# A change to a kernel

A Trainium2 kernel in raw Bass. Each change is traced through the code before it is run; then its result is given, and at the end why.

## The inputs

From the reference program:

~~~python
kernel_name = 'mk_xattn_seq_d1_seqx_r4_994c63'
~~~

The reference program's inputs, by name, type and shape:

~~~text
x: float32 [4, 1024, 256]
ctx_1024: float32 [4, 154, 256]
L0_xattn_W_qkv: float32 [256, 768]
L0_xattn_W_self_out: float32 [256, 256]
L0_xattn_W_q: float32 [256, 256]
L0_xattn_W_kv: float32 [256, 512]
L0_xattn_W_cross_out: float32 [256, 256]
L0_xattn_W1: float32 [256, 1024]
L0_xattn_b1: float32 [1024]
L0_xattn_W2: float32 [1024, 256]
L0_xattn_b2: float32 [256]
L0_xattn_ln1_scale: float32 [256]
L0_xattn_ln1_bias: float32 [256]
L0_xattn_ln2_scale: float32 [256]
L0_xattn_ln2_bias: float32 [256]
L0_xattn_ln3_scale: float32 [256]
L0_xattn_ln3_bias: float32 [256]
~~~

## The kernel

This version passes the check below. Parts that the changes do not touch are left out, as marked.

~~~python
from contextlib import ExitStack
import concourse.bass as bass
from concourse import mybir
ALU = mybir.AluOpType
ACT = mybir.ActivationFunctionType
AX = mybir.AxisListType
F32 = mybir.dt.float32
BF16 = mybir.dt.bfloat16
F32R = mybir.dt.float32r
P = 128
EPS = 1e-6
MASKED = -1e30
# ... lines 13 to 16 left out
):
    B, L, D = x.shape
    LX = ctx_in.shape[1]
    F = w1.shape[1]
    H, DK = 16, 16
    SCALE = float(DK) ** -0.5
    KC = D // P
    FC = F // P
    HF = 512
    TT = HF // P
    NV = DK + 1
    KPX = LX // 2
    NPART = 3
# ... lines 30 to 34 left out
    MROWS = P - NPART
# ... lines 36 to 47 left out
    max_rows = dram("max_rows", (2, NPART, 32, P), BF16)
# ... lines 49 to 52 left out
    with ExitStack() as ctx:
        def sb(name, shape, dt=F32):
            return ctx.enter_context(nc.sbuf_tensor(name, shape, dt))
        def sem(name):
            return ctx.enter_context(nc.semaphore(name))
        bank = ctx.enter_context(nc.psum_tensor("bank", [P, 8, HF], F32))
# ... lines 59 to 63 left out
        with ExitStack() as early:
            def sb_early(name, shape):
                return early.enter_context(nc.sbuf_tensor(name, shape, F32R))
# ... lines 67 to 80 left out
        zeros = sb("zeros", [32, P])
# ... lines 82 to 99 left out
        nm = sb("nm", [32, 2, NPART, P], BF16)
        nmf = sb("nmf", [32, P])
        nmr = sb("nmr", [32, P])
# ... lines 103 to 106 left out
        with ExitStack() as room:
            def sb_room(name, shape, dt=F32):
                return room.enter_context(nc.sbuf_tensor(name, shape, dt))
# ... lines 110 to 114 left out
            q_st, k_st = [q for q, _ in stacks], [k for _, k in stacks]
# ... lines 116 to 122 left out
            vstx = sb_room("vstx", [KPX, 2, H, NV])
# ... lines 124 to 127 left out
        nxT_hi, nxT_lo = sb("nxT_hi", [P, 2, KC, HF], F32R), sb("nxT_lo", [P, 2, KC, HF], F32R)
# ... lines 129 to 133 left out
        w_high_a, w_low_a, w_ordered = sem("w_high_a"), sem("w_low_a"), sem("w_ordered")
# ... lines 135 to 159 left out
        A, C, E = Dense("A", False, 4), Dense("C", True, 2), Dense("E", True, 0)
        x1_stored = [sem(f"x1_stored{i}") for i in range(2)]
        v_ready, v_evac = sem("v_ready"), sem("v_evac")
        v_stored = [sem(f"v_stored{i}") for i in range(2)]
# ... lines 164 to 174 left out
        class Attention:
            def __init__(self, n, causal, kp, nkb, qp, kp_dram, v_dram, out_dram, s_banks, acc, m_banks):
# ... lines 177 to 199 left out
                for x in self.steps:
                    first, upto = upto * self.MT // whole, upto + x[3]
                    self.beside.append(range(first, upto * self.MT // whole))
                self.M0 = (len(self.beside[0]) + 1) // 2
                self.last = [max(s for s in range(self.NS) if self.steps[s][0] == hf) for hf in range(2)]
# ... lines 205 to 209 left out
                self.m_free = sem(f"{n}_m_free")
# ... lines 211 to 214 left out
                self.nm_hi = sem(f"{n}_nm_hi")
                self.nmr_done = sem(f"{n}_nmr_done")
                self.nm_mid = sem(f"{n}_nm_mid")
                self.nm_ready = sem(f"{n}_nm_ready")
                self.rows_out = [sem(f"{n}_rows_out{i}") for i in range(2)]
                self.rows_in = [sem(f"{n}_rows_in{i}") for i in range(2)]
# ... lines 221 to 228 left out
            def tile_use(self, v, n):
                if isinstance(v, int) and v == 0:
                    return n
                return (self.MT + 1) * v + n - (n < self.M0)
            def turn_use(self, v):
# ... lines 234 to 242 stand in the diff
        def order_heads(copy, dst, src, c, done):
            for k in range(KC):
                (copy)(
                    dst[:, k, P * c:P * c + P].rearrange("p (g d i) -> p g d i", g=2, d=DK),
                    src[:, k, P * c:P * c + P].rearrange("p (i g d) -> p g d i", g=2, d=DK)).then_inc(done, 1)
        def keys_of(a, w):
            return k_st[w][:, :, :].rearrange("p i t -> p (i t)")[:, 0:4 * a.nk].rearrange("p (i t) -> p i t", i=4)
        def fill_stacks(eng, w, filled):
            for st, value in ((q_st[w], 0.0), (k_st[w], ONES_BF2)):
# ... lines 252 to 263 left out
        def _(sp):
            def load_x(ph, src, b, hf):
                sp.dma_start(xt[:, hf], tokens(src, b, hf)).then_inc(ph.x_in[hf], 16)
            def load_ctx(b):
                sp.dma_start(cx[:, :, :], one(ctx_in, b).rearrange("b (k p) d -> p (b k) d", p=KPX)).then_inc(cx_in, 16)
            for s in range(4):
                sp.sem_inc(A.parts_stored[s], 16)
            for s in range(2):
                sp.sem_inc(v_stored[s], 16)
                sp.sem_inc(px_stored[s], 16)
            sp.sem_inc(vx_stored, 16)
# ... lines 275 to 285 stand in the diff
                        sp.wait_ge(A.parts_ready, 10 * b + 4 * hf + s + 1)
                        sp.dma_start(one(dst, 2 * b + s % 2).rearrange("u s p t -> p (u s) t")[:, :, HF * hf:HF * hf + HF],
                                     parts[:, s]).then_inc(A.parts_stored[s], 16)
# ... lines 289 to 294 stand in the diff
                for c in range(2):
                    sp.wait_ge(A.parts_ready, 10 * b + 8 + c + 1)
                    sp.dma_start(one(kx_parts, 2 * b + c).rearrange("u s p t -> p (u s) t"),
                                 partsx[:, c]).then_inc(px_stored[c], 16)
# ... lines 299 to 306 stand in the diff
                    for r, first, count in RUNS[side] if side in sides else ():
                        rows = one(src, u).rearrange("u s (g d i) t -> (u s) g d (i t)", g=2, d=DK)[:, w % 2]
                        rows = rows[first:first + count] if side == "k" else rows[first:first + 1].to_broadcast([count, DK, 4 * n])
                        sp.dma_start(st[w][DK * r:DK * (r + count), :, :].rearrange("p i t -> p (i t)")[:, 0:4 * n],
                                     rows).then_inc(a.stack_in[w], 16)
            def load_values(a, v0, b):
                c = v0 % 4 // 2
# ... lines 314 to 325 stand in the diff
                sp.wait_ge(v_stored[s], 16 + 16 * B)
# ... lines 327 to 339 stand in the diff
                        sp.wait_ge(a.oC_ready[hf], 1 + u + 1)
                        sp.dma_start(one(a.out_dram, u).rearrange("u p t -> p (u t)")[:, HF * hf:HF * hf + HF],
                                     oC[:, hf]).then_inc(a.oC_stored[hf], 16)
                def window(v0, b):
                    v = v0 + 4 * b
                    if v0 + 3 < 4 * B:
                        if v0:
# ... lines 347 to 353 stand in the diff
                    if v0 and v0 % 2 == 0:
                        store(v0 - 1, b)
# ... lines 356 to 362 stand in the diff
                        window(w, b)
                for hf in range(2):
                    sp.wait_ge(a.oC_stored[hf], 16 + 16 * 2)
                then()
# ... lines 367 to 371 left out
            def load_dense(ph, src, cdram, b, hf):
                load_x(ph, src, b, hf)
# ... lines 374 to 378 left out
            attention(SA, first_c)
            for s in range(2):
                sp.sem_inc(C.parts_stored[s], 16)
                sp.sem_inc(x1_stored[s], 16)
            for v in range(3):
                load_stacks(XA, v, 0, "k")
            def sums_c(b, hf, more):
                sp.wait_ge(C.xn_done, 2 + 2 * (2 * b + hf) + 2)
                sp.dma_start(tokens(x1_dram, b, hf), xn[:, hf]).then_inc(x1_stored[hf], 16)
                if more:
                    load_dense(C, x, self_ctx, b + 1, hf)
            def parts_c(b, hf):
                for c in range(2):
                    sp.wait_ge(C.parts_ready, 2 * (2 * b + hf) + c + 1)
                    sp.dma_start(one(qx_parts, 2 * b + c).rearrange("u s p t -> p (u s) t")[:, :, HF * hf:HF * hf + HF],
                                 parts[:, c]).then_inc(C.parts_stored[c], 16)
# ... lines 395 to 403 left out
            for s in range(2):
                sp.wait_ge(C.parts_stored[s], 16 + 16 * 2)
# ... lines 406 to 409 left out
            for s in range(2):
                sp.wait_ge(C.parts_stored[s], 16 + 16 * 2 * B)
# ... lines 412 to 415 left out
            def first_e():
                for hf in range(2):
                    load_x(E, x1_dram, 0, hf)
# ... lines 419 to 421 left out
            attention(XA, first_e)
            def store_e(b, left):
                for hf in range(2):
# ... lines 425 to 430 left out
                    if left:
                        load_x(E, x1_dram, b + 1, hf)
# ... lines 433 to 441 left out
        def _(pe):
            def transposes(ph, n, hf, b0):
                pe.wait_ge(ph.nx_ready, n + 1)
                for k in range(KC):
                    for t in range(TT):
                        last = pe.transpose(bank[:, b0 + k, P * t:P * t + P], nx[:, hf, t, P * k:P * k + P], ident[:, :])
                    last.then_inc(ph.tp_ready, 1)
            def project(dst, w, cols, src):
# ... lines 450 to 457 stand in the diff
                return last
            def max_tile(a, v0, b, n, ring):
                v, w = v0 + 4 * b, v0 % 4
                blocks, k0, keys, _ = a.tiles[n]
                use, m = a.tile_use(v, n), a.m_banks[a.tile_use(v0, n) % ring]
                if n == 0:
                    pe.wait_ge(a.stack_in[w], 16 * 2 * NPART * (v0 // 4 + b + 1))
                    if v0 == 3 and a is SA:
                        pe.wait_ge(st_filled, 6)
                if v0 or n >= ring:
                    pe.wait_ge(a.m_free, use - ring + 1)
                for j, (i, qb) in enumerate(divmod(x, 8) for x in blocks):
                    masked = a.causal and k0 + keys == P * (qb + 1)
                    last = pe.matmul(bank[:, m, keys * j:keys * j + keys], q_st[w][0:MROWS, i, P * qb:P * qb + P],
                                     keys_of(a, w)[0:MROWS, i, k0:k0 + keys], start=True, stop=not masked)
                    if masked:
                        last = pe.matmul(bank[:, m, keys * j + keys - P:keys * j + keys], ident_bf[:, :], causal_bf[:, :],
                                         start=False, stop=True)
                last.then_inc(a.m_ready, 1)
            def turn(a, v0, b, ring):
                v, par = v0 + 4 * b, v0 % 2
                use, m = a.turn_use(v0) + 4 * b * (a.MT + 1), a.m_banks[a.turn_use(v0) % ring]
                if a.causal:
                    pe.wait_ge(a.mxc_ready, v + 1)
                pe.wait_ge(a.m_free, use - (min(a.M0, ring - 1) if v0 < 4 * B - 1 else 0))
                src = mxc[:, par] if a.causal else mx[:, par, 0]
                pe.transpose(bank[0:32, m, 0:P], src, ident[:, :]).then_inc(a.m_ready, 1)
            def first_tiles(a, tiles, ring):
                for v, n in tiles:
                    max_tile(a, v, 0, n, ring)
                    if v == 1 and n == a.M0 - 1:
# ... lines 489 to 505 stand in the diff
                        pe.wait_ge(cxT_ready, b + 1)
                    if hf == 0 or more:
                        pe.wait_ge(A.nxT_ready, KC * n + KC)
                        transposes(A, n + 1, 1 - hf, 0)
# ... lines 510 to 521 stand in the diff
                        for k in range(KC):
                            for kb in range(2):
# ... lines 524 to 543 stand in the diff
            with pe.Fori(0, B - 2) as b:
# ... lines 545 to 552 stand in the diff
                    v, w = v0 + 4 * b, v0 % 4
                    hf, kb, lo, n = a.steps[s]
                    m = a.s_banks[(4 * (a.NS * v0 + s) + i) % a.SB]
                    if s == 0 and i == 0:
                        pe.wait_ge(a.rows_in[v0 % 2], 16 * (v0 // 2 + 2 * b + 1))
                    pe.wait_ge(a.exp_done, 4 * (a.NS * v + s) + i + 1)
                    pe.matmul(bank[0:a.kp, m, 0:n], keys_of(a, w)[:, i, a.kp * kb:a.kp * kb + a.kp],
                              q_st[w][:, i, lo:lo + n], start=True, stop=True).then_inc(a.st_ready, 1)
                def weigh(v0, b, s):
                    v, w = v0 + 4 * b, v0 % 4
                    hf, kb, lo, n = a.steps[s]
                    if s == 0 and w % 2 == 0:
                        pe.wait_ge(a.v_in[w // 2], 16 * (v0 // 4 + b + 1))
                    if kb == 0:
# ... lines 567 to 571 left out
                    for i in range(4):
                        pt = (4 * (a.NS * v0 + s) + i) % NPT
                        col = 8 * NV * kb + NV * (2 * i + w % 2)
                        last = pe.matmul(bank[32 * i:32 * i + 32, a.acc[hf % a.AB], lo - HF * hf:lo - HF * hf + n],
                                         v_cur[w // 2][0:a.kp, col:col + 32],
                                         probs[0:a.kp, pt, 0:n], start=(kb == 0), stop=(s == a.last[hf]))
                    last.then_inc(a.pv_done, 1)
# ... lines 579 to 592 left out
                pe.wait_ge(a.m_free, 2 * a.MT + 1)
                sequence(pe, a, slot)
            pe.wait_ge(v_evac, 2 + 5 * B)
            pe.wait_ge(A.rest_ready, 10 + 10 * B)
            attention(SA)
            def out_project(ph, w, b, hf):
                n = 2 * b + hf
                pe.wait_ge(ph.x_in[hf], 32 * b + 32)
                for i in range(2):
                    pe.wait_ge(ph.xn_done, 2 + 2 * n + i - 1)
                    for t in range(2 * i, 2 * i + 2):
                        for k in range(KC):
                            last = pe.matmul(bank[:, i, D * (t % 2):D * (t % 2) + D], cT[:, hf, k, P * t:P * t + P], w[:, k, :],
# ... lines 606 to 628 left out
            def out_project_e(b, hf):
                n = 2 * b + hf
                pe.wait_ge(c_lo, n + 1)
                for i in range(2):
                    pe.wait_ge(E.xn_done, 2 + 2 * n + i - 1)
                    for t in range(2 * i, 2 * i + 2):
                        last = product(bank[:, i, D * (t % 2):D * (t % 2) + D],
# ... lines 636 to 638 left out
            def dense_e(b, more):
                for hf in range(2):
# ... lines 641 to 652 left out
                    for i in range(2):
                        pe.wait_ge(y_done, 2 + 2 * n + i - 1)
                        for t in range(2 * i, 2 * i + 2):
                            last = product(bank[:, 6 + i, D * (t % 2):D * (t % 2) + D],
                                           [(hT_hi[:, f, P * t:P * t + P], hT_lo[:, f, P * t:P * t + P], w2_hi[:, f, :], w2_lo[:, f, :])
                                            for f in range(FC)])
                        last.then_inc(f_ready, 1)
                        if i == 0 and (hf == 0 or more):
                            transposes(E, n + 1, 1 - hf, 2)
            pe.wait_ge(XA.acc_free, 2 + 2 * 4 * B)
            pe.wait_ge(XA.exp_done, XA.SB + 4 * 4 * B * XA.NS)
# ... lines 664 to 670 left out
        def _(act):
# ... lines 672 to 679 left out
            for dst, src in ((wso_sb, w_self_out), (wq_sb, w_q), (wco_sb, w_cross_out)):
                act.dma_start(dst[:, :, :], src.rearrange("(k p) n -> p k n", p=P)).then_inc(w_late, 16)
            act.sem_inc(v_evac, 2)
            act.sem_inc(h_evac, 2)
            act.sem_inc(SA.exp_done, SA.SB)
            act.sem_inc(XA.exp_done, XA.SB)
            def scaled(ph, i, n, hf, b0):
                for k in range(KC):
                    act.wait_ge(ph.tp_ready, 2 * n + k + 1)
                    act.activation(nxT[:, hf, k, :], bank[:, b0 + k, :], ACT.Identity, bias=lnb_sb[:, i, k:k + 1],
# ... lines 690 to 692 left out
            def high(ph, use, dst, src):
                act.wait_ge(ph.p_ready, use + 1)
                act.copy(dst, src).then_inc(ph.hi_ready, 1)
            def middle(ph, prime, use, dst, src):
                act.wait_ge(ph.rest_ready, prime + use + 1)
                act.copy(dst, src).then_inc(ph.mid_done, 1)
            def values_a(b, hf, i):
# ... lines 700 to 706 stand in the diff
                act.copy(nxT_hi[:, hf, k, :], nxT[:, hf, k, :]).then_inc(nxT_high_a, 1)
            def dense_a(b, more):
                for hf in range(2):
                    n = 2 * b + hf
                    ahead = hf == 0 or more
                    for s in range(4):
                        act.wait_ge(A.parts_stored[s], 16 * n + 16)
                        high(A, 10 * b + 4 * hf + s, parts[:, s, 0, :], bank[:, 2 + s % 2, :])
                        if s == 0 and ahead:
                            scaled(A, 0, n + 1, 1 - hf, 0)
                        if s:
# ... lines 718 to 723 stand in the diff
                    middle(A, 10, 10 * b + 4 * hf + 3, parts[:, 3, 1, :], rest[:, 3])
# ... lines 725 to 733 stand in the diff
                for c in range(2):
                    middle(A, 10, 10 * b + 8 + c, partsx[:, c, 1, :], restx[:, c])
# ... lines 736 to 742 stand in the diff
            for k in range(KC):
                act.copy(wv_hi[:, k, :], wqkv_sb[:, k, 2 * D:3 * D]).then_inc(w_high_a, 1)
            scaled(A, 0, 0, 0, 0)
            for k in range(KC):
                tokens_high(0, 0, k)
            for c in range(2):
                order_heads(act.copy, wkx_hi, wkv_sb, c, w_high_a)
            for k in range(KC):
                act.copy(wvx_hi[:, k, :], wkv_sb[:, k, D:2 * D]).then_inc(w_high_a, 1)
            with act.Fori(0, B - 1) as b:
                dense_a(b, True)
            dense_a(B - 1, False)
            for dst, src in ((w1_sb, w1), (w2_sb, w2)):
                act.dma_start(dst[:, :, :], src.rearrange("(k p) n -> p k n", p=P)).then_inc(w_ffn, 16)
            def attention(a):
                def slot(q, b):
# ... lines 759 to 764 left out
                    act.wait_ge(a.pv_done, step + 1)
                    for i in range(4):
                        act.wait_ge(a.st_ready, 4 * step + i + 1)
                        use = 4 * (a.NS * v0 + s) + i
# ... lines 769 to 774 stand in the diff
                    n = 2 * b + hf
                    scaled(C, 1, n, hf, 2)
                    for c in range(2):
                        act.wait_ge(C.parts_stored[c], 16 * n + 16)
                        high(C, 2 * n + c, parts[:, c, 0, :], bank[:, 4 + c, :])
                    for c in range(2):
                        middle(C, 2, 2 * n + c, parts[:, c, 1, :], rest[:, c])
            attention(XA)
            def context_high(b, hf):
                act.wait_ge(c_in[hf], 16 * b + 16)
                act.copy(cT_hi[:, hf], cT[:, hf]).then_inc(c_hi, 1)
            def scaled_e(n, hf):
                scaled(E, 2, n, hf, 2)
                for k in range(KC):
                    act.wait_ge(E.nxT_ready, 2 * n + k + 1)
                    act.copy(nxT_hi[:, hf, k, :], nxT[:, hf, k, :]).then_inc(nxT_high, 1)
            def dense_e(b, more):
                for hf in range(2):
                    n = 2 * b + hf
                    for f in range(FC):
                        act.wait_ge(h_ready, FC * n + f + 1)
                        act.wait_ge(h_lo, FC * n + f + 1)
                        act.activation(hT[:, f % HRING, :], bank[:, 4 + f % 2, :], ACT.Relu, bias=b1_sb[:, f:f + 1]).then_inc(h_evac, 1)
                        if f == 1 and (hf == 0 or more):
                            context_high(b + hf, 1 - hf)
                    if hf == 0 or more:
# ... lines 801 to 807 left out
        def _(dve):
            fill_stacks(dve, 0, ones_ok)
            dve.memset(vst[:, :, :, :, DK:NV].rearrange("p a t h e -> p (a t h) e"), 1.0).then_inc(ones_ok, 1)
            dve.memset(vstx[:, :, :, DK:NV].rearrange("p k h e -> p (k h) e"), 1.0).then_inc(ones_ok, 1)
# ... lines 812 to 822 left out
            def moments(ph, src, n, hf):
                for t in range(TT):
                    last = dve.bn_stats(stats[:, hf, t, :], src[:, hf, t, :])
                last.then_inc(ph.stat_done, 1)
                dve.wait_ge(ph.stat_done, n + 1)
                dve.sem_inc(ph.stat_seen, 1)
                for t in range(TT):
                    last = dve.bn_aggr(mv[:, hf, t, :], stats[:, hf, t, :])
                last.then_inc(ph.var_ready, 1)
            def normalize(ph, src, n, hf):
                dve.wait_ge(ph.rstd_ready, n + 1)
                for t in range(TT):
                    last = dve.tensor_scalar(nx[:, hf, t, :], src[:, hf, t, :], mv[:, hf, t, 0:1], rstd[:, hf, t:t + 1],
                                             ALU.subtract, ALU.mult)
                last.then_inc(ph.nx_ready, 1)
            def split(ph, use, dst, src, hi):
                dve.wait_ge(ph.hi_ready, use + 1)
                dve.tensor_tensor(dst, src, hi, ALU.subtract).then_inc(ph.rest_ready, 1)
            def max_tile(a, v0, b, n, ring):
                v, par = v0 + 4 * b, v0 % 2
                blocks, _, keys, part = a.tiles[n]
                use, m = a.tile_use(v, n), a.m_banks[a.tile_use(v0, n) % ring]
                dve.wait_ge(a.m_ready, use + 1)
                dve.tensor_reduce(mx[:, par, part, blocks.start:blocks[-1] + 1:blocks.step],
                                  bank[:, m, 0:len(blocks) * keys].rearrange("p (q k) -> p q k", k=keys), AX.X, ALU.max
                                  ).then_inc(a.m_free, 1)
                if a.causal and n == a.MT - 1:
                    dve.wait_ge(a.m_free, use + 1)
                    dve.tensor_tensor(mxc[:, par], mx[:, par, 0], mx[:, par, 1], ALU.max).then_inc(a.mxc_ready, 1)
            def negate(a, v0, b, ring):
                v = v0 + 4 * b
                use, m = a.turn_use(v0) + 4 * b * (a.MT + 1), a.m_banks[a.turn_use(v0) % ring]
                if v0:
                    dve.wait_ge(a.nm_ready, v)
                dve.wait_ge(a.m_ready, use + 1)
                dve.tensor_scalar(nmf[:, :], bank[0:32, m, 0:P], -1.0, None, ALU.mult).then_inc(a.m_free, 1)
            def first_tiles(a, tiles, ring):
                for v, n in tiles:
                    max_tile(a, v, 0, n, ring)
                    if v == 1 and n == a.M0 - 1:
                        negate(a, 0, 0, ring)
            def moments_a(b, hf):
                dve.wait_ge(A.x_in[hf], 16 * b + 16)
                moments(A, xt, 2 * b + hf, hf)
            def tokens_low(n, hf, k):
                dve.wait_ge(nxT_high_a, KC * n + k + 1)
                dve.tensor_tensor(nxT_lo[:, hf, k, :], nxT[:, hf, k, :], nxT_hi[:, hf, k, :].bitcast(F32),
                                  ALU.subtract).then_inc(nxT_low_a, 1)
# ... lines 871 to 893 stand in the diff
                moments_a(0, hf)
                normalize(A, xt, hf, hf)
            for k in range(KC):
# ... lines 897 to 904 stand in the diff
                    dve.wait_ge(a.oN_done, 2 + 2 * v + hf - 1)
                    dve.wait_ge(a.pv_done, PROBS_STEPS + a.NS * v + a.last[hf] + 1)
                    dve.transpose(oT[:, hf].rearrange("p c d -> p (c d)"), bank[:, a.acc[hf % a.AB], :]).then_inc(a.acc_free, 1)
                def invert(v0, b, hf):
                    n = 2 * (v0 + 4 * b) + hf
                    dve.wait_ge(a.acc_free, 2 + n + 1)
                    dve.reciprocal(rs[:, hf, :], oT[:, hf, :, DK]).then_inc(a.rs_done, 1)
# ... lines 912 to 916 left out
                def slot(q, b):
# ... lines 918 to 920 left out
                    if a is XA and v0 == 4 * B - 2 and s in (1, 2):
# ... lines 922 to 928 left out
                    for hf in range(2):
                        v1, s1 = divmod(q - LAG, a.NS)
                        if 0 <= v1 < 4 * B and s1 == a.last[hf]:
                            turn_sums(v1, b, hf)
                        v1, s1 = divmod(q - TAIL, a.NS)
                        if v1 >= 0 and v1 % 2 and s1 == a.last[hf]:
# ... lines 935 to 944 left out
            def weights_split(w, hi, lo, n):
                dve.tensor_copy(hi[:, :, :], w[:, :, :]).then_inc(w_high, 1)
                dve.wait_ge(w_high, n)
                dve.tensor_tensor(lo[:, :, :], w[:, :, :], hi[:, :, :].bitcast(F32), ALU.subtract).then_inc(w_low, 1)
            attention(SA)
            def residual(ph, b, hf, per=16):
                n = 2 * b + hf
                dve.wait_ge(ph.x_in[hf], per * b + per)
                for i in range(2):
                    dve.wait_ge(ph.o_ready, 2 * n + i + 1)
                    dve.tensor_tensor(xn[:, hf, 2 * i:2 * i + 2, :], xt[:, hf, 2 * i:2 * i + 2, :],
                                      bank[:, i, :].rearrange("p (t d) -> p t d", t=2), ALU.add).then_inc(ph.xn_done, 1)
# ... lines 957 to 985 left out
            def scaled_low(n, hf):
                for k in range(KC):
                    dve.wait_ge(nxT_high, 2 * n + k + 1)
                    dve.tensor_tensor(nxT_lo[:, hf, k, :], nxT[:, hf, k, :], nxT_hi[:, hf, k, :].bitcast(F32),
                                      ALU.subtract).then_inc(nxT_low, 1)
# ... lines 991 to 993 left out
            def dense_e(b, more):
                for hf in range(2):
# ... lines 996 to 1006 left out
                    for i in range(2):
                        dve.wait_ge(f_ready, 2 * n + i + 1)
                        dve.tensor_tensor(xn[:, hf, 2 * i:2 * i + 2, :], xt[:, hf, 2 * i:2 * i + 2, :],
                                          bank[:, 6 + i, :].rearrange("p (t d) -> p t d", t=2), ALU.add).then_inc(y_done, 1)
            for hf in range(2):
                dve.wait_ge(XA.oC_stored[hf], 16 + 16 * 2 * B)
# ... lines 1013 to 1020 left out
        def _(pool):
# ... lines 1022 to 1028 left out
            pool.memset(zeros[:, :], 0.0).then_inc(pool_const, 1)
# ... lines 1030 to 1035 left out
            def deviation(ph, n, hf):
                pool.wait_ge(ph.var_ready, n + 1)
                pool.tensor_tensor(veps[:, hf, :], mv[:, hf, :, 1], eps_sb[:, :], ALU.add).then_inc(ph.eps_done, 1)
                pool.wait_ge(ph.eps_done, n + 1)
                pool.tensor_tensor(rstd[:, hf, :], veps[:, hf, :], minus_half[:, :], ALU.pow).then_inc(ph.rstd_ready, 1)
# ... lines 1041 to 1052 stand in the diff
                pool.wait_ge(w_high_a, use + 1)
                pool.tensor_tensor(lo, raw, hi.bitcast(F32), ALU.subtract).then_inc(w_low_a, 1)
            def heads_low(lo, raw, hi, c, use):
                for k in range(KC):
                    weights_low(lo[:, k, P * c:P * c + P].rearrange("p (g d i) -> p g d i", g=2, d=DK),
                                raw[:, k, P * c:P * c + P].rearrange("p (i g d) -> p g d i", g=2, d=DK),
                                hi[:, k, P * c:P * c + P].rearrange("p (g d i) -> p g d i", g=2, d=DK), use + k)
# ... lines 1060 to 1063 left out
            for k in range(KC):
                weights_low(wv_lo[:, k, :], wqkv_sb[:, k, 2 * D:3 * D], wv_hi[:, k, :], KC * 4 + k)
            for c in range(2):
                heads_low(wkx_lo, wkv_sb, wkx_hi, c, KC * (5 + c))
            for k in range(KC):
                weights_low(wvx_lo[:, k, :], wkv_sb[:, k, D:2 * D], wvx_hi[:, k, :], KC * 7 + k)
            pool.wait_ge(w_low_a, KC * 8)
            fill_stacks(pool, 2, st_filled)
            pool.wait_ge(st_filled, 4)
            with pool.Fori(0, B - 1) as b:
                dense_a(b, True)
            dense_a(B - 1, False)
            pool.wait_ge(A.parts_ready, 10 * B)
            pool.wait_ge(v_evac, 2 + 5 * B)
# ... lines 1078 to 1082 left out
            for a in (SA, XA):
                pool.sem_inc(a.oN_done, 2)
            def attention(a):
                def mask(v0, b, s):
                    for p in range(2):
                        use = 4 * (a.NS * v0 + s) + 2 * p
                        pool.wait_ge(a.exp_done, a.SB + use + 2 + 4 * b * 4 * a.NS)
                        pool.sem_inc(a.exp_seen, 1)
# ... lines 1091 to 1108 stand in the diff
                        pool.wait_ge(a.oC_ready[hf], 1 + u)
                    pool.wait_ge(a.rs_done, 2 * v + hf + 1)
                    pool.tensor_tensor(oN[:, hf, :, DK * g:DK * g + DK], oT[:, hf, :, 0:DK],
                                       rs[:, hf, :].unsqueeze(2).to_broadcast([P, 16, DK]), ALU.mult).then_inc(a.oN_done, 1)
                def slot(q, b):
                    v0, s = q // a.NS, q % a.NS
                    for hf in range(2):
                        v1, s1 = divmod(q - LAG, a.NS)
                        if 0 <= v1 < 4 * B and s1 == a.last[hf]:
                            divide(v1, b, hf)
# ... lines 1119 to 1126 stand in the diff
                for hf in range(2):
                    n = 2 * b + hf
                    if more:
                        deviation(C, n + 2, hf)
# ... lines 1131 to 1137 left out
            attention(XA)
            pool.wait_ge(w_late, 16 * 4)
            def ahead_e(n, hf):
                deviation(E, n, hf)
                pool.wait_ge(E.xn_done, 2 + 2 * n + 2)
                pool.tensor_tensor(xt[:, hf], xn[:, hf], b2_sb[:, :].unsqueeze(1).to_broadcast([P, TT, D]),
                                   ALU.add).then_inc(xb_ready, 1)
            def dense_e(b, more):
                for hf in range(2):
                    n = 2 * b + hf
                    for f in range(FC):
                        pool.wait_ge(h_hi, FC * n + f + 1)
                        pool.tensor_tensor(hT_lo[:, f, :], hT[:, f % HRING, :], hT_hi[:, f, :].bitcast(F32), ALU.subtract).then_inc(h_lo, 1)
                    if hf == 0 or more:
# ... lines 1152 to 1177 left out
~~~

## The check

Each version is built for the chip and then run in the instruction-level simulator with its race detector on. The run must end, and the outputs must be finite and agree with the reference within bounds. A version can fail by a data race, a semaphore race, a deadlock, NaN or inf, wrong values, a read of memory that it has not written, or a refusal by the build. The simulator fills memory that was never written with NaN and refuses most reads of bytes that still belong to an earlier tile.

## Change 1, to the kernel above

~~~diff
--- before.py
+++ after.py
@@ -234,9 +234,11 @@
                 return (self.MT + 1) * (v + 1) - 1 + self.M0 * (v < 4 * B - 1)
         SA = Attention("S", True, P, L // P, q_parts, k_parts, v_aug, self_ctx, [0, 1, 2], [3], [4, 5, 6, 7])
         XA = Attention("X", False, KPX, 2, qx_parts, kx_parts, vx_aug, cross_ctx, [0, 1, 2, 3], [4], [5, 6, 7])
-        EARLY_BANKS = 2
-        early_slots = [[], [], []] + [
-            [(x // SA.MT, x % SA.MT) for x in range(2 * SA.MT * i // 21, 2 * SA.MT * (i + 1) // 21)] for i in range(21)]
+        EARLY_BANKS, EARLY_SLOTS, EARLY_FROM = 3, 12, 6
+        n_slots = 4 * EARLY_SLOTS - EARLY_FROM
+        early_slots = [[]] * EARLY_FROM + [
+            [(x // SA.MT, x % SA.MT) for x in range(2 * SA.MT * i // n_slots, 2 * SA.MT * (i + 1) // n_slots)]
+            for i in range(n_slots)]
         LAG = 2
         TAIL = LAG + 1
         PROBS_STEPS = NPT // 4
@@ -275,11 +277,7 @@
             for hf in range(2):
                 load_x(A, x, 0, hf)
             load_ctx(0)
-            def store_a(b, more):
-                if more:
-                    for hf in range(2):
-                        sp.wait_ge(A.nx_ready, 2 * b + hf + 1)
-                        load_x(A, x, b + 1, hf)
+            def store_a(b, more, ahead, then=None):
                 for hf in range(2):
                     for s in range(4):
                         dst = (q_parts, k_parts)[s // 2]
@@ -289,6 +287,11 @@
                     sp.wait_ge(v_evac, 2 + 5 * b + 2 * hf + 2)
                     sp.dma_start(tokens(v_aug, b, hf),
                                  vst[:, hf].rearrange("p t h e -> p t (h e)")).then_inc(v_stored[hf], 16)
+                    if ahead:
+                        sp.wait_ge(A.nx_ready, 2 * b + 2 + hf + 1)
+                        load_x(A, x, b + 2, hf)
+                    if then and hf == 0:
+                        then()
                 if more:
                     sp.wait_ge(ctp_ready, b + 1)
                     load_ctx(b + 1)
@@ -299,8 +302,11 @@
                 sp.wait_ge(v_evac, 2 + 5 * b + 5)
                 sp.dma_start(one(vx_aug, b).rearrange("b (k p) e -> p (b k) e", p=KPX),
                              vstx[:, :].rearrange("p k h e -> p k (h e)")).then_inc(vx_stored, 16)
+            for hf in range(2):
+                sp.wait_ge(A.nx_ready, hf + 1)
+                load_x(A, x, 1, hf)
             with sp.Fori(0, B - 2) as b:
-                store_a(b, True)
+                store_a(b, True, True)
             def load_stacks(a, v0, b, sides="qk"):
                 w, u = v0 % 4, v0 // 2 + 2 * b
                 for side, st, src, n in (("q", q_st, a.q_dram, L), ("k", k_st, a.k_dram, a.nk)):
@@ -314,12 +320,19 @@
                 sp.dma_start(v_cur[c][0:a.kp, 0:a.nkb * 8 * NV].rearrange("p (k e) -> p k e", k=a.nkb),
                              one(a.v_dram, v0 // 4 + b).rearrange("b (k p) (c e) -> p (b k) c e", p=a.kp, c=2)[:, :, c]
                              ).then_inc(a.v_in[c], 16)
+            def rows(a, v0, b):
+                v, par = v0 + 4 * b, v0 % 2
+                sp.wait_ge(a.nm_ready, v + 1)
+                sp.dma_start(max_rows[par].rearrange("s r t -> r s t"), nm[:, par]).then_inc(a.rows_out[par], 16)
+                sp.wait_ge(a.rows_out[par], 16 * (v0 // 2 + 2 * b + 1))
+                sp.dma_start(q_st[v0 % 4][MROWS:P, :, :],
+                             max_rows[par].rearrange("s (i q) t -> s i (q t)", i=4)).then_inc(a.rows_in[par], 16)
             for s in range(4):
                 sp.wait_ge(A.parts_stored[s], 16 + 16 * 2)
-            for v in range(3):
-                load_stacks(SA, v, 0)
-            store_a(B - 2, True)
-            store_a(B - 1, False)
+            load_stacks(SA, 0, 0)
+            store_a(B - 2, True, False, lambda: load_stacks(SA, 1, 0))
+            store_a(B - 1, False, False, lambda: rows(SA, 0, 0))
+            load_stacks(SA, 2, 0)
             for s in range(4):
                 sp.wait_ge(A.parts_stored[s], 16 + 16 * 2 * B)
             for s in range(2):
@@ -327,13 +340,6 @@
                 sp.wait_ge(px_stored[s], 16 + 16 * B)
             sp.wait_ge(vx_stored, 16 + 16 * B)
             def attention(a, then):
-                def rows(v0, b):
-                    v, par = v0 + 4 * b, v0 % 2
-                    sp.wait_ge(a.nm_ready, v + 1)
-                    sp.dma_start(max_rows[par].rearrange("s r t -> r s t"), nm[:, par]).then_inc(a.rows_out[par], 16)
-                    sp.wait_ge(a.rows_out[par], 16 * (v0 // 2 + 2 * b + 1))
-                    sp.dma_start(q_st[v0 % 4][MROWS:P, :, :],
-                                 max_rows[par].rearrange("s (i q) t -> s i (q t)", i=4)).then_inc(a.rows_in[par], 16)
                 def store(v0, b):
                     u = v0 // 2 + 2 * b
                     for hf in range(2):
@@ -347,7 +353,7 @@
                             sp.wait_ge(a.st_ready, 4 * a.NS * v)
                         load_stacks(a, v0 + 3, b)
                     if v0 + 1 < 4 * B:
-                        rows(v0 + 1, b)
+                        rows(a, v0 + 1, b)
                     if v0 + 3 < 4 * B and v0 % 2 == 0:
                         sp.wait_ge(a.pv_done, PROBS_STEPS + a.NS * v)
                         load_values(a, v0 + 3, b)
@@ -356,7 +362,8 @@
                 for hf in range(2):
                     sp.sem_inc(a.oC_stored[hf], 16)
                 load_values(a, 1, 0)
-                rows(0, 0)
+                if a is XA:
+                    rows(a, 0, 0)
                 window(0, 0)
                 with sp.Fori(0, B - 1) as b:
                     for w in range(1, 5):
@@ -450,8 +457,10 @@
                 for k in range(KC):
                     last = pe.matmul(dst, w[:, k, cols], src[:, k, :], start=(k == 0), stop=(k == KC - 1))
                 return last
-            def product(dst, terms):
+            def product(dst, terms, between=None):
                 for j, (a_hi, a_lo, b_hi, b_lo) in enumerate(terms):
+                    if between and j:
+                        between(j - 1)
                     pe.matmul(dst, a_hi, b_lo, start=(j == 0), stop=False)
                     pe.matmul(dst, a_lo, b_hi, start=False, stop=False)
                     last = pe.matmul(dst, a_hi, b_hi, start=False, stop=(j == len(terms) - 1))
@@ -489,17 +498,20 @@
                         turn(a, 0, 0, ring)
             pe.wait_ge(w_in, 16 * 9)
             pe.wait_ge(consts_ok, 3)
-            def values_a(b, hf, i):
-                pe.wait_ge(v_evac, 2 + 5 * b + ((0, -1), (1, 2))[hf][i])
+            def values_a(b, hf, i, between):
+                pe.wait_ge(v_evac, 2 + 5 * b + 2 * hf + i)
                 for t in range(2 * i, 2 * i + 2):
-                    last = product(bank[:, 6 + i, D * (t % 2):D * (t % 2) + D],
+                    last = product(bank[:, 7, D * (t % 2):D * (t % 2) + D],
                                    [(nxT_hi[:, hf, k, P * t:P * t + P], nxT_lo[:, hf, k, P * t:P * t + P], wv_hi[:, k, :],
                                      wv_lo[:, k, :]) for k in range(KC)])
+                    if t == 2 * i:
+                        between(hf, 6 + 4 * i)
                 last.then_inc(v_ready, 1)
+                between(hf, 7 + 4 * i)
             def dense_a(b, more, early=None):
                 def between(hf, j):
                     if early:
-                        first_tiles(SA, early[6 * hf + j], EARLY_BANKS)
+                        first_tiles(SA, early[EARLY_SLOTS * hf + j], EARLY_BANKS)
                 for hf in range(2):
                     n = 2 * b + hf
                     if hf:
@@ -510,12 +522,15 @@
                     pe.wait_ge(w_low_a, 2 * D // P * KC)
                     pe.wait_ge(nxT_low_a, KC * n + KC)
                     for s in range(4):
-                        use = 10 * b + 4 * hf + s
+                        use, j = 10 * b + 4 * hf + s, 2 * s if s < 3 else 8
                         pe.wait_ge(A.rest_ready, 10 + use - 1)
                         product(bank[:, 2 + s % 2], [(wqk_hi[:, k, P * s:P * s + P], wqk_lo[:, k, P * s:P * s + P],
-                                                      nxT_hi[:, hf, k, :], nxT_lo[:, hf, k, :]) for k in range(KC)]
-                                ).then_inc(A.p_ready, 1)
-                        between(hf, s)
+                                                      nxT_hi[:, hf, k, :], nxT_lo[:, hf, k, :]) for k in range(KC)],
+                                lambda _, j=j: between(hf, j)).then_inc(A.p_ready, 1)
+                        between(hf, j + 1)
+                        if s == 2:
+                            pe.wait_ge(w_low_a, (2 * D // P + 1) * KC)
+                            values_a(b, hf, 0, between)
                     if hf == 0:
                         pe.wait_ge(A.nxT_ready, KC * n + 2 * KC)
                         pe.wait_ge(cx_in, 16 * b + 16)
@@ -524,20 +539,17 @@
                                 last = pe.transpose(bank[:, 0, LX * k + KPX * kb:LX * k + KPX * kb + KPX],
                                                     cx[:, kb, P * k:P * k + P], ident[0:KPX, 0:KPX])
                         last.then_inc(ctp_ready, 1)
-                    pe.wait_ge(w_low_a, (2 * D // P + 1) * KC)
-                    for i in range(2):
-                        values_a(b, hf, i)
-                        between(hf, 4 + i)
+                    values_a(b, hf, 1, between)
                 pe.wait_ge(w_low_a, (3 * D // P + 2) * KC)
                 pe.wait_ge(cxT_low, b + 1)
                 for c in range(2):
                     pe.wait_ge(A.rest_ready, 10 + 10 * b + 8 + c - 1)
                     product(bank[:, 2 + c, 0:LX], [(wkx_hi[:, k, P * c:P * c + P], wkx_lo[:, k, P * c:P * c + P],
                                                     cxT_hi[:, k, :], cxT_lo[:, k, :]) for k in range(KC)]).then_inc(A.p_ready, 1)
-                pe.wait_ge(v_evac, 2 + 5 * b + 3)
+                pe.wait_ge(v_evac, 2 + 5 * b + 4)
                 for kb in range(2):
                     ks = slice(KPX * kb, KPX * kb + KPX)
-                    last = product(bank[0:KPX, 6, D * kb:D * kb + D],
+                    last = product(bank[0:KPX, 7, D * kb:D * kb + D],
                                    [(cxT_hi[:, k, ks], cxT_lo[:, k, ks], wvx_hi[:, k, :], wvx_lo[:, k, :]) for k in range(KC)])
                 last.then_inc(v_ready, 1)
             transposes(A, 0, 0, 0)
@@ -545,8 +557,8 @@
                 dense_a(b, True)
             pe.wait_ge(ones_ok, 6)
             pe.wait_ge(st_filled, 4)
-            dense_a(B - 2, True, early_slots[:12])
-            dense_a(B - 1, False, early_slots[12:])
+            dense_a(B - 2, True, early_slots[:2 * EARLY_SLOTS])
+            dense_a(B - 1, False, early_slots[2 * EARLY_SLOTS:])
             def attention(a):
                 pe.sem_inc(a.pv_done, PROBS_STEPS)
                 def scores(v0, b, s, i):
@@ -700,7 +712,7 @@
                 act.wait_ge(v_ready, 5 * b + 2 * hf + i + 1)
                 for t in range(2 * i, 2 * i + 2):
                     last = act.copy(vst[:, hf, t, :, 0:DK],
-                                    bank[:, 6 + i, D * (t % 2):D * (t % 2) + D].rearrange("p (h d) -> p h d", d=DK))
+                                    bank[:, 7, D * (t % 2):D * (t % 2) + D].rearrange("p (h d) -> p h d", d=DK))
                 last.then_inc(v_evac, 1)
             def tokens_high(n, hf, k):
                 act.wait_ge(A.nxT_ready, KC * n + k + 1)
@@ -718,6 +730,9 @@
                             middle(A, 10, 10 * b + 4 * hf + s - 1, parts[:, s - 1, 1, :], rest[:, s - 1])
                         if s in (1, 2) and ahead:
                             tokens_high(n + 1, 1 - hf, s - 1)
+                        if s == 2:
+                            act.wait_ge(v_stored[hf], 16 * b + 16)
+                            values_a(b, hf, 0)
                     if hf == 0:
                         act.wait_ge(ctp_ready, b + 1)
                         act.copy(cxT[:, :, :], bank[:, 0, 0:KC * LX].rearrange("p (k t) -> p k t", k=KC)).then_inc(cxT_ready, 1)
@@ -725,9 +740,7 @@
                     if hf == 0:
                         act.wait_ge(cxT_ready, b + 1)
                         act.copy(cxT_hi[:, :, :], cxT[:, :, :]).then_inc(cxT_high, 1)
-                    act.wait_ge(v_stored[hf], 16 * b + 16)
-                    for i in range(2):
-                        values_a(b, hf, i)
+                    values_a(b, hf, 1)
                 for c in range(2):
                     act.wait_ge(px_stored[c], 16 * b + 16)
                     high(A, 10 * b + 8 + c, partsx[:, c, 0, :], bank[:, 2 + c, 0:LX])
@@ -736,7 +749,7 @@
                 act.wait_ge(vx_stored, 16 * b + 16)
                 act.wait_ge(v_ready, 5 * b + 5)
                 for kb in range(2):
-                    last = act.copy(vstx[:, kb, :, 0:DK], bank[0:KPX, 6, D * kb:D * kb + D].rearrange("p (h d) -> p h d", d=DK))
+                    last = act.copy(vstx[:, kb, :, 0:DK], bank[0:KPX, 7, D * kb:D * kb + D].rearrange("p (h d) -> p h d", d=DK))
                 last.then_inc(v_evac, 1)
             for c in range(4):
                 order_heads(act.copy, wqk_hi, wqkv_sb, c, w_high_a)
@@ -769,6 +782,9 @@
                         act.activation(probs[0:a.kp, use % NPT, 0:n], bank[0:a.kp, a.s_banks[use % a.SB], 0:n], ACT.Exp,
                                        scale=SCALE).then_inc(a.exp_done, 1)
                 sequence(act, a, slot)
+            act.wait_ge(A.parts_ready, 10 * B)
+            for s in range(4):
+                act.wait_ge(A.parts_stored[s], 16 + 16 * 2 * B)
             attention(SA)
             with act.Fori(0, B) as b:
                 for hf in range(2):
@@ -871,23 +887,27 @@
             def dense_a(b, more, early=None):
                 def between(hf, j):
                     if early:
-                        first_tiles(SA, early[6 * hf + j], EARLY_BANKS)
+                        first_tiles(SA, early[EARLY_SLOTS * hf + j], EARLY_BANKS)
                 for hf in range(2):
                     n = 2 * b + hf
                     for s in range(4):
+                        for j in range(2):
+                            between(hf, (2 * s if s < 3 else 8) + j)
                         split(A, 10 * b + 4 * hf + s, rest[:, s], bank[:, 2 + s % 2, :], parts[:, s, 0, :])
-                        if s == 0 and more:
-                            moments_a(b + 1, hf)
                         if s in (1, 2) and (hf == 0 or more):
                             tokens_low(n + 1, 1 - hf, s - 1)
-                        between(hf, s)
+                        if s == 2:
+                            if more:
+                                moments_a(b + 1, hf)
+                            for j in range(2):
+                                between(hf, 6 + j)
                     if more:
                         normalize(A, xt, n + 2, hf)
                     if hf == 0:
                         dve.wait_ge(cxT_high, b + 1)
                         dve.tensor_tensor(cxT_lo[:, :, :], cxT[:, :, :], cxT_hi[:, :, :].bitcast(F32), ALU.subtract).then_inc(cxT_low, 1)
-                    for i in range(2):
-                        between(hf, 4 + i)
+                    for j in range(2):
+                        between(hf, 10 + j)
                 for c in range(2):
                     split(A, 10 * b + 8 + c, restx[:, c], bank[:, 2 + c, 0:LX], partsx[:, c, 0, :])
             for hf in range(2):
@@ -897,8 +917,8 @@
                 tokens_low(0, 0, k)
             with dve.Fori(0, B - 2) as b:
                 dense_a(b, True)
-            dense_a(B - 2, True, early_slots[:12])
-            dense_a(B - 1, False, early_slots[12:])
+            dense_a(B - 2, True, early_slots[:2 * EARLY_SLOTS])
+            dense_a(B - 1, False, early_slots[2 * EARLY_SLOTS:])
             def attention(a):
                 def turn_sums(v0, b, hf):
                     v = v0 + 4 * b
@@ -1041,12 +1061,26 @@
             def lowest(ph, use, src, mid, low):
                 pool.wait_ge(ph.mid_done, use + 1)
                 pool.tensor_tensor(low, src, mid, ALU.subtract).then_inc(ph.parts_ready, 1)
+            def negated_parts(a, v0, b):
+                v, par = v0 + 4 * b, v0 % 2
+                if v0 >= 2:
+                    pool.wait_ge(a.rows_in[par], 16 * (v0 // 2 + 2 * b))
+                pool.wait_ge(a.m_free, a.turn_use(v0) + 4 * b * (a.MT + 1) + 1)
+                pool.tensor_tensor(nm[:, par, 0, :], nmf[:, :], zeros[:, :], ALU.add).then_inc(a.nm_hi, 1)
+                pool.wait_ge(a.nm_hi, v + 1)
+                pool.tensor_tensor(nmr[:, :], nmf[:, :], nm[:, par, 0, :], ALU.subtract).then_inc(a.nmr_done, 1)
+                pool.wait_ge(a.nmr_done, v + 1)
+                pool.tensor_tensor(nm[:, par, 1, :], nmr[:, :], zeros[:, :], ALU.add).then_inc(a.nm_mid, 1)
+                pool.wait_ge(a.nm_mid, v + 1)
+                pool.tensor_tensor(nm[:, par, 2, :], nmr[:, :], nm[:, par, 1, :], ALU.subtract).then_inc(a.nm_ready, 1)
             def dense_a(b, more):
                 for hf in range(2):
                     for s in range(4):
                         lowest(A, 10 * b + 4 * hf + s, rest[:, s], parts[:, s, 1, :], parts[:, s, 2, :])
-                        if s == 1 and more:
+                        if s == 2 and more:
                             deviation(A, 2 * (b + 1) + hf, hf)
+                    if not more and hf == 0:
+                        negated_parts(SA, 0, 0)
                 for c in range(2):
                     lowest(A, 10 * b + 8 + c, restx[:, c], partsx[:, c, 1, :], partsx[:, c, 2, :])
             def weights_low(lo, raw, hi, use):
@@ -1091,18 +1125,6 @@
                         tri = probs[:, use % NPT:use % NPT + 2, 0:P]
                         pool.affine_select(out=tri, in_=tri, compare_op=ALU.is_ge, fill=0.0, base=0,
                                            pattern=[[0, 2], [1, P]], channel_multiplier=-1).then_inc(a.mask_done, 1)
-                def negated_parts(v0, b):
-                    v, par = v0 + 4 * b, v0 % 2
-                    if v0 >= 2:
-                        pool.wait_ge(a.rows_in[par], 16 * (v0 // 2 + 2 * b))
-                    pool.wait_ge(a.m_free, a.turn_use(v0) + 4 * b * (a.MT + 1) + 1)
-                    pool.tensor_tensor(nm[:, par, 0, :], nmf[:, :], zeros[:, :], ALU.add).then_inc(a.nm_hi, 1)
-                    pool.wait_ge(a.nm_hi, v + 1)
-                    pool.tensor_tensor(nmr[:, :], nmf[:, :], nm[:, par, 0, :], ALU.subtract).then_inc(a.nmr_done, 1)
-                    pool.wait_ge(a.nmr_done, v + 1)
-                    pool.tensor_tensor(nm[:, par, 1, :], nmr[:, :], zeros[:, :], ALU.add).then_inc(a.nm_mid, 1)
-                    pool.wait_ge(a.nm_mid, v + 1)
-                    pool.tensor_tensor(nm[:, par, 2, :], nmr[:, :], nm[:, par, 1, :], ALU.subtract).then_inc(a.nm_ready, 1)
                 def divide(v0, b, hf):
                     v, g, u = v0 + 4 * b, v0 % 2, v0 // 2 + 2 * b
                     if not g:
@@ -1119,8 +1141,9 @@
                     if v0 < 4 * B and s in a.diag:
                         mask(v0, b, s)
                     if s == 0 and v0 + 1 < 4 * B:
-                        negated_parts(v0 + 1, b)
-                negated_parts(0, 0)
+                        negated_parts(a, v0 + 1, b)
+                if a is XA:
+                    negated_parts(a, 0, 0)
                 sequence(pool, a, slot)
             attention(SA)
             def dense_c(b, more):
~~~

### Trace

1. Hunks in order.
- Slot table: `EARLY_BANKS` 3; 6 empty slots plus `n_slots` lists.
- SP: `store_a` gains `ahead` and `then`; x loads move one batch further ahead.
- SP: stack loads are split, and `rows` is hoisted with `a` as a parameter. Touched: `x_in`, `nx_ready`, `stack_in`, `nm_ready`, `rows_out`, `rows_in`.
- PE: `product` gains `between`; values move to bank 7 only; there are 12 slots per half.
- ACT: values i=0 moves after s==2, and new waits stand before `attention(SA)`.
- DVE: slots come before each `split`, and `moments_a` moves after s==2.
- Pool: `negated_parts` is hoisted, with one call inside `dense_a(B - 1)`; `deviation` moves to s==2.

2. Do the slot lists match on PE and DVE? `n_slots` = 48-6 = 42, so there are 48 lists, 24 per `dense_a`. The width D is H*DK = 256, so KC = 2 and `product` calls `between` once, at j=1.
PE per half: s=0 gives 0,1; s=1 gives 2,3; s=2 gives 4,5; values 0 gives 6,7; s=3 (j=8) gives 8,9; values 1 gives 10,11.
DVE: 0,1, split 0, 2,3, split 1, 4,5, split 2, 6,7, 8,9, split 3, 10,11. The order is the same. The last slice bound is 2*MT*42//42 = 2*MT, so every tile of v=0 and v=1 is placed.

3. Does the third early bank collide with values? `m_banks` index 0..2 gives banks 4, 5, 6. Values and vx now both write bank 7, and both ACT copies read bank 7. Projections use 2,3 and transposes 0,1. An early matmul inside an open accumulation group goes to another bank, so its start flag clears no bits of that group; the Trainium skill's PSUM page limits the clearing to the output's bank.

4. Is single-bank reuse of 7 ordered? Value use u = 5b+2hf+i waits `v_evac` 2+u, with 2 primed: u=0 needs 2, u=1 needs 3, which is the first evacuation. vx is use 5b+4 and waits 2+5b+4. Batch 1's first use waits 7, which includes vx. ACT waits `v_ready` u+1. One use at a time follows.

5. Ring 3: tile `use` waits `m_free` use-2, meaning the tile three back was reduced. The first three of v=0 wait for nothing, and banks 4-6 had no earlier user. The turn has use MT+M0 and waits use - min(M0, 2); its bank's previous user is use-3, which needs count use-2. With M0 at least 1 that is met. At the switch to the attention's own ring, `pe.wait_ge(a.m_free, 2 * a.MT + 1)` shows that all early uses are free.

6. Can PE and DVE wait on each other? PE's product s needs splits up to s-2. A tile in slot 2s needs tiles three back reduced; DVE reaches slots 2s-2 and 2s-1 before split s-1. Should it need slot 2s itself, split s-1 waits only on ACT's `high` s-1, whose product is done.
After split 2, DVE runs `tokens_low`, which needs ACT `tokens_high`, issued before ACT's new values wait. `moments_a(b+1)` needs x of b+1, taken in step 7. Split 3 comes after slots 8,9, and PE issues slot 9 after product 3. `normalize` needs Pool after lowest s=2, which needs ACT's middle 2, issued after `high` s=3. There is no cycle.

7. x loads. Before the loop: x 0, then x 1 after `nx_ready` hf+1. `store_a(b)` waits `nx_ready` 2b+2+hf+1, the normalize of batch b+1, then loads b+2. At b=0 that waits 3 and 4; the last trip b=B-3 loads B-1. `moments_a` for B-1 runs in `dense_a(B-2)`, which matches. The normalize done is the last reader of that half of xt, and moments precede it. SP's position after the half's stores needs `v_evac` of the same half, which does not depend on x of b+2.

8. Does moving values 0 break `vst` or the operand buffers? ACT waits `v_stored[hf]` 16b+16 before values 0, and i=1 follows on ACT. `tokens_high` overwrites the other half's `nxT_hi` only after ACT has waited `v_ready` for that half's values 1 at the previous half's end. The moved `w_low_a` wait precedes the first read of `wv_lo`, and Pool produces those before its dense phase.

9. Stacks: slot 6 of `dense_a(B-2)` needs stack 0. SP loads it after `parts_stored` 48 and after `store_a(B-3)`, none of which needs PE in B-2. The tile x=MT is i=21, list 27, batch B-1 hf 0 j=3. Stack 1 is loaded after hf 0 of B-2, earlier. Stack 2 comes after `store_a(B-1)` and is first used in the attention.

10. Rows of v=0: SP waits `nm_ready` 1 after hf 0 of B-1. Pool gives it after the fourth `lowest` of that half, once DVE's negate lifts `m_free` to turn_use+1. If the turn falls in hf 1, does hf 1 need the blocked Pool or SP? ACT needs `parts_stored` of hf 0, and those stores precede `then()`. px, vx and `v_stored[1]` are from B-2. DVE does no normalize since `more` is false. So PE and DVE reach the turn.

11. Who reads `q_st[0][MROWS:P]` while rows lands? Early max tiles read `[0:MROWS]` only; scores wait `rows_in`. `nmf` is not rewritten before `nm_ready` v. XA still calls both routines in its attention, and SA's calls are guarded, so counts stay one per v. Every later call passes `a`.

12. Do `nm` and `nmr` overlay weights still in use, since `early` closes before them? Their addresses rest on left-out lines. `zeros` is memset early and must survive, and `nmf` was already written by the early turn; `nm` and `nmr` stand beside them, all after `early`. Nothing printed puts them at odds. The pool_const wait for `zeros` is also left out.

13. The largest lost ordering: formerly `rows(0, 0)` followed SP's waits for all stores, so `rows_in` held scores and hence exp's writes of `probs` behind them. Now `rows_in` may arrive while hf 1 stores run. ACT replaces it with `parts_ready` 10*B and all four `parts_stored` at 16+32B, covering `rest`, `restx` and `parts`. `px_stored`, `v_stored` and `vx_stored` are not waited there. Whether `probs` shares bytes with `partsx` or `vst` depends on left-out allocations.
PE's banks 0-3 are held by `v_evac` 2+5B and `rest_ready` 10+10B. `oT`, `rs`, `oN` and `oC` come after `pv_done`, hence `v_in`, which SP issues after its full set of waits.

14. Operands: the hoisted Pool ops are unchanged and in SBUF. Counts, banks and slot orders agree, and no cycle appears. The riskiest access is exp's first write of `probs`, closed by `act.wait_ge(A.parts_stored[s], 16 + 16 * 2 * B)` as far as the printed lines show; if an overlay also reached `partsx`, a data race would come first. The forecast is a pass.

Verdict before the run: it passes the check (chance of passing: 77 in 100).

### Result

The version passed the check.

## Why change 1 passed

A near version failed with a data race:

~~~text
RaceCondition: Single-core race (core 0)
WRITE(probs) without proper synchronization with prior op READ(probs) which is Pool instruction #89, but this WRITE is only synchronized with Pool instructions through #88.
Prior Instruction I-12225 :  PL TensorTensor wait:S[A_mid_done]>=35 out=[dt.bfloat16@probs_set+1024:[[16384, 128], [1, 512]]] in=[dt.float32@probs_set+4096:[[8192, 128], [1, 512]], dt.bfloat16@probs_set+512:[[16384, 128], [1, 512]]] op=AluOpType.subtract  update:S[A_parts_ready]++1
[cut]
~~~

From that version to this one:

~~~diff
--- before.py
+++ after.py
@@ -783,4 +783,7 @@
                                        scale=SCALE).then_inc(a.exp_done, 1)
                 sequence(act, a, slot)
+            act.wait_ge(A.parts_ready, 10 * B)
+            for s in range(4):
+                act.wait_ge(A.parts_stored[s], 16 + 16 * 2 * B)
             attention(SA)
             with act.Fori(0, B) as b:
~~~

The easiest place to break is exp's first write of `probs`. Before the change, `rows(0, 0)` followed SP's waits on every store, and Pool's `negated_parts(0, 0)` followed its last `lowest`. `rows_in` gates the scores, so the chain through `rows_in`, `st_ready` and exp covered all of that.

The change puts `negated_parts(SA, 0, 0)` between the halves of `dense_a(B - 1, False)`, so `rows_in` says nothing about the second half. ACT now closes the gap itself: `act.wait_ge(A.parts_ready, 10 * B)` covers every `lowest` on Pool, and the four waits `A.parts_stored[s]` cover the DMA reads of `parts`.

The near version lacks just these lines. Its message names a Pool subtraction waiting `A_mid_done` at 35, hence use 34 = 10·3 + 4·1 + 0: batch 3, second half, s=0. That is the first `lowest` after the hoisted call if B is 4. The write was ordered through Pool #88, likely the last op of `negated_parts`, but not #89. All three operands of #89 lie in `probs_set`. The writing instruction is not named; likely it is exp.

The deciding rule comes from the message and the code: a write into reused bytes must be ordered after every earlier read of them, here one on Pool.

On a chip. No chip run of this version is shown, and a pass in the simulator leaves that open.

The trace in hindsight. Step 13 decided it: it found the ordering lost with the hoisted `rows` and named the two ACT waits that replace it. The near version's message puts `rest` and `parts` inside `probs_set` and reports a write of `probs` that conflicts with a read there. 

Steps 12 and 13 left the placement of `nm`, `nmr`, `zeros`, `partsx` and `vst` to left-out lines. The pass shows no unordered access there in the simulator run; it does not print the layout.

To carry over. When a hoist lets a semaphore fire earlier, list every access its old position ordered by implication, above all the last reads of buffers whose bytes a later phase reuses, and find the explicit wait that now covers each.
